# A change to a kernel

A Trainium2 kernel in Tile. Each change is traced through the code before it is run; then its result is given, and at the end why.

## The inputs

From the reference program:

~~~python
kernel_name = 'mk_gnn_resnorm_d1_gnn_r8_a28e6c'
def setup_inputs(seed: int=0):
    np.random.seed(seed)
    _w = jnp.asarray
    def _rec_inputs():
        import jax
        import jax.numpy as jnp
        _gk = jax.random.key(seed)
        x = -0.0005121 + 1.001 * jax.random.normal(jax.random.fold_in(_gk, 1), (6250, 64), jnp.float32)
        src = jax.random.randint(jax.random.fold_in(_gk, 2), (200000,), 0, 6250, jnp.int32)
        dst = jax.random.randint(jax.random.fold_in(_gk, 3), (200000,), 0, 6250, jnp.int32)
        _o = jnp.argsort(dst, stable=True)
        src = src[_o]
        dst = dst[_o]
        edge_attr_32 = 0.000196303 + 1.00016 * jax.random.normal(jax.random.fold_in(_gk, 11), (200000, 32), jnp.float32)
        edge_attr_9 = 1.05584e-05 + 1.00008 * jax.random.normal(jax.random.fold_in(_gk, 12), (200000, 9), jnp.float32)
        node_vec = 0.00452826 + 1.00397 * jax.random.normal(jax.random.fold_in(_gk, 14), (6250,), jnp.float32)
        return (x, src, dst, edge_attr_32, edge_attr_9, node_vec)
    x, src, dst, edge_attr_32, edge_attr_9, node_vec = _rec_inputs()
    def _L0_gnn_setup():
        import jax, jax.numpy as jnp
        import numpy as np
        N = 6250
        E = 100000
        F = 64
        M = 9
        D = 32
        H = 64
        AVG_DEG = E / N
        key = jax.random.key(seed)
        ks = jax.random.split(key, 14)
        features = jax.random.normal(ks[0], (N, F), jnp.float32)
        edge_index = jax.random.randint(ks[1], (2, E), 0, N)
        edge_attr = jax.random.normal(ks[2], (E, D), jnp.float32)
        edge_sh = jax.random.normal(ks[3], (E, M), jnp.float32)
        c_noise = jax.random.normal(ks[4], (N,), jnp.float32)
        W1 = jax.random.normal(ks[5], (D, H), jnp.float32) / np.sqrt(D)
        b1 = jnp.zeros((H,), jnp.float32)
        W2 = jax.random.normal(ks[6], (H, M), jnp.float32) / np.sqrt(H)
        b2 = jnp.zeros((M,), jnp.float32)
        W_tp = jax.random.normal(ks[7], (F, M, F), jnp.float32) / np.sqrt(F * M)
        Wn1 = jax.random.normal(ks[8], (1, H), jnp.float32)
        bn1 = jnp.zeros((H,), jnp.float32)
        Wn2 = jax.random.normal(ks[9], (H, 2 * F), jnp.float32) / np.sqrt(H)
        bn2 = jnp.zeros((2 * F,), jnp.float32)
        return dict(features=features, edge_index=edge_index, edge_attr=edge_attr, edge_sh=edge_sh, c_noise=c_noise, W1=W1, b1=b1, W2=W2, b2=b2, W_tp=W_tp, Wn1=Wn1, bn1=bn1, Wn2=Wn2, bn2=bn2)
    _L0_gnn_all = _L0_gnn_setup()
    _L0_gnn_in = {k: v for k, v in _L0_gnn_all.items() if k in ('W1', 'b1', 'W2', 'b2', 'W_tp', 'Wn1', 'bn1', 'Wn2', 'bn2')}
    del _L0_gnn_all
    return {'x': x, 'src': src, 'dst': dst, 'edge_attr_32': edge_attr_32, 'edge_attr_9': edge_attr_9, 'node_vec': node_vec, 'L0_gnn_W1': _L0_gnn_in['W1'], 'L0_gnn_b1': _L0_gnn_in['b1'], 'L0_gnn_W2': _L0_gnn_in['W2'], 'L0_gnn_b2': _L0_gnn_in['b2'], 'L0_gnn_W_tp': _L0_gnn_in['W_tp'], 'L0_gnn_Wn1': _L0_gnn_in['Wn1'], 'L0_gnn_bn1': _L0_gnn_in['bn1'], 'L0_gnn_Wn2': _L0_gnn_in['Wn2'], 'L0_gnn_bn2': _L0_gnn_in['bn2']}
~~~

## The kernel

This version passes the check below.

~~~python
from contextlib import ExitStack
import concourse.bass as bass
import concourse.tile as tile
from concourse import mybir
from concourse._compat import with_exitstack
F32 = mybir.dt.float32
I32 = mybir.dt.int32
BF16 = mybir.dt.bfloat16
AF = mybir.ActivationFunctionType
ALU = mybir.AluOpType
AX = mybir.AxisListType
P = 128
N, F, M, D, H, E = 6250, 64, 9, 32, 64, 200000
NJ = 49
NPAD = P * NJ
NT = (E + P - 1) // P
KB = 16
NBLK = (NT + KB - 1) // KB
W = 8
WM = W * M
ZT = 8
FB = 2
AHEAD = 6
LB = 2
Q = 3
J = 7
EPS = 1e-5
KH = 8
NROW = NPAD + P
NACC = 4
def rows(ap, n):
    return bass.AP(tensor=ap.tensor, offset=ap.offset, ap=[[0, n]] + [list(s) for s in ap.ap])
def lo_block(g):
    return (g - 1) // 2
def picked(g):
    return Q if g % 2 or g % 8 == 0 else Q - 1
def tiles(g):
    return min(KB, NT - g * KB)
@with_exitstack
def gnn_resnorm_kernel(ctx: ExitStack, tc: tile.TileContext, x, src, dst, dst_row, ea, sh, cn,
                       w1, b1, w2, b2, wtp, wn1, bn1, wn2, bn2, out):
    nc = tc.nc
    consts = ctx.enter_context(tc.tile_pool(name="consts", bufs=1))
    dram = ctx.enter_context(tc.tile_pool(name="dram", bufs=1, space=bass.MemoryType.DRAM))
    src_i = consts.tile([P, NBLK * KB], I32)
    dst_i = consts.tile([P, NBLK * KB], I32)
    w1bd = consts.tile([P, 2 * H], F32)
    b1c = consts.tile([P, 1], F32)
    w2bd = consts.tile([P, 2, M], F32)
    b2r = consts.tile([P, M], F32)
    wtc2 = consts.tile([P, 5, F], F32)
    flag_i = consts.tile([1, 1], I32)
    gam = consts.tile([P, NJ, F], F32)
    xb = consts.tile([P, NJ, F], F32)
    eps = consts.tile([P, 1], F32)
    with ExitStack() as fast:
        loads = fast.enter_context(tc.tile_pool(name="loads", bufs=3))
        work = fast.enter_context(tc.tile_pool(name="work", bufs=2))
        gath = fast.enter_context(tc.tile_pool(name="gath", bufs=AHEAD + 1))
        keep = fast.enter_context(tc.tile_pool(name="keep", bufs=1))
        psum = fast.enter_context(tc.tile_pool(name="psum", bufs=1, space=bass.MemoryType.PSUM))
        late = fast.enter_context(tc.tile_pool(name="late", bufs=2))
        hs, hs_dma = {}, {}
        def gather(g):
            hs[g] = gath.tile([P, KB, F], F32, tag="hs", name=f"hs{g}")
            hs_dma[g] = [nc.gpsimd.indirect_dma_start(
                out=hs[g][:, t - g * KB, :], out_offset=None, in_=x,
                in_offset=bass.IndirectOffsetOnAxis(ap=src_i[:, t:t + 1], axis=0))
                for t in range(g * KB, g * KB + tiles(g) - picked(g))]
        acc = keep.tile([P, NJ, F], F32)
        ident = keep.tile([P, P], F32)
        w2p = keep.tile([P, D], F32)
        b2c = keep.tile([P, 1], F32)
        xs = [keep.tile([P, J, J * F], BF16, name=f"xs{i}") for i in range(3)]
        wi = keep.tile([P, W], F32)
        nf = keep.tile([P, 2 * P], F32)
        lo = keep.tile([P, NBLK], F32)
        nk = keep.tile([P, J], F32)
        li = keep.tile([P, J], F32)
        ones2 = keep.tile([2, P], BF16)
        rel = keep.tile([P, NBLK * KB], F32)
        nid = keep.tile([P, NBLK], F32)
        first_f = keep.tile([KB, NBLK], F32)
        bad = keep.tile([P, 4], F32)
        ext = keep.tile([P, 4], F32)
        C = NBLK * Q
        jl = keep.tile([P, C], F32)
        kd = dram.tile([2, C, P], BF16, name="kd")
        cn_d = dram.tile([P, NJ], F32, name="cn_d")
        cn_v = cn_d.rearrange("p j -> (p j)")
        wn1c = keep.tile([H, 1], F32)
        bn1c = keep.tile([H, 1], F32)
        wn2a = keep.tile([H + 1, 2 * F], F32)
        ht = [keep.tile([H + 1, 4, P], F32, name=f"ht{k}") for k in range(2)]
        def setup_edges(temp):
            nc.vector.memset(w1bd, 0.0)
            nc.vector.memset(w2bd, 0.0)
            nc.sync.dma_start(src_i[:, 0:AHEAD * KB], src[:, 0:AHEAD * KB])
            for q in range(4):
                nc.sync.dma_start(w1bd[q * D:(q + 1) * D, (q % 2) * H:(q % 2 + 1) * H], w1)
            nc.sync.dma_start(src_i[:, AHEAD * KB:], src[:, AHEAD * KB:])
            row_i = temp.tile([1, NBLK * KB], I32)
            nc.scalar.dma_start(row_i, dst[0:1, :])
            first_i = temp.tile([NBLK, KB], I32)
            nc.scalar.dma_start(first_i, dst[0].rearrange("(g k) -> g k", k=KB))
            cn_j = temp.tile([NJ, P], F32)
            nc.scalar.dma_start(cn_j, cn)
            for s in range(2):
                nc.scalar.dma_start(b1c[s * H:(s + 1) * H, :], b1.unsqueeze(1))
            xk = gam.rearrange("p (h l) f -> p h (l f)", h=J)
            x_v = x.rearrange("(p h l) f -> p h (l f)", h=J, l=J)
            for h0, h1 in ((0, 2), (2, 4), (4, 7)):
                nc.scalar.dma_start(xk[:, h0:h1, :], x_v[:, h0:h1, :])
            load(0)
            for s in range(2):
                nc.sync.dma_start(w2bd[s * H:(s + 1) * H, s, :], w2)
            nc.sync.dma_start(dst_i, dst)
            nc.vector.memset(w2p, 0.0)
            nc.vector.memset(b2c, 0.0)
            for s in range(2):
                nc.sync.dma_start(w2p[s * H:(s + 1) * H, s * M:(s + 1) * M], w2)
                for c in range(4):
                    q = c * D + s * M
                    nc.sync.dma_start(b2c[q:q + M, :], b2.unsqueeze(1))
            nc.vector.memset(acc, 0.0)
            for k in range(2):
                nc.vector.memset(ht[k][H:H + 1], 1.0)
            lo_i = temp.tile([P, NBLK], I32)
            nc.gpsimd.iota(lo_i, pattern=[[P, NBLK // 2], [P, 2]], base=-P, channel_multiplier=0)
            n_i = temp.tile([P, 2 * P], I32)
            nc.gpsimd.iota(n_i, pattern=[[1, 2 * P]], base=0, channel_multiplier=0)
            sel_i = temp.tile([KB, P], I32)
            nc.gpsimd.iota(sel_i, pattern=[[1, P]], base=0, channel_multiplier=-W)
            p_i = temp.tile([P, 1], I32)
            nc.gpsimd.iota(p_i, pattern=[[1, 1]], base=0, channel_multiplier=1)
            nk_i = temp.tile([P, J], I32)
            nc.gpsimd.iota(nk_i, pattern=[[P, J]], base=0, channel_multiplier=1)
            for g in range(AHEAD):
                gather(g)
            one = temp.tile([1, 1], F32)
            nc.vector.memset(one, 0.0)
            one_o = temp.tile([1, 1], F32)
            nc.scalar.activation(one_o, one, AF.Silu)
            row_f = temp.tile([1, NBLK * KB], F32)
            nc.scalar.copy(row_f, row_i)
            first_t = temp.tile([NBLK, KB], F32)
            nc.scalar.copy(first_t, first_i)
            nc.vector.memset(ones2, 1.0)
            ones1 = temp.tile([1, P], F32)
            nc.vector.memset(ones1, 1.0)
            nc.vector.memset(eps, EPS)
            nc.vector.tensor_copy(nf, n_i)
            pf = temp.tile([P, 1], F32)
            nc.vector.tensor_copy(pf, p_i)
            nc.vector.tensor_scalar(ident, nf[:, 0:P], pf, None, op0=ALU.is_equal)
            nc.vector.tensor_copy(nk, nk_i)
            nc.vector.tensor_copy(wi, n_i[:, 0:W])
            nc.vector.tensor_copy(li, n_i[:, 0:J])
            s_f = temp.tile([P, NBLK, Q], F32)
            nc.vector.tensor_copy(s_f[:, 0:NBLK - 1, :],
                                  src_i.rearrange("p (g k) -> p g k", k=KB)[:, 0:NBLK - 1, KB - Q:])
            nc.vector.tensor_copy(s_f[:, NBLK - 1, :], src_i[:, NT - Q:NT])
            s_f = s_f.rearrange("p g k -> p (g k)")
            ti = [temp.tile([P, C], I32, name=f"ti{i}") for i in range(2)]
            kp = temp.tile([P, C], F32)
            kh = temp.tile([P, C], F32)
            rest = temp.tile([P, C], F32)
            nc.vector.tensor_scalar(ti[0], s_f, 2675.0, None, op0=ALU.mult)
            nc.vector.tensor_scalar(ti[0], ti[0], 17, None, op0=ALU.logical_shift_right)
            nc.vector.tensor_copy(kp, ti[0])
            nc.vector.scalar_tensor_tensor(rest, kp, -float(J * J), s_f, op0=ALU.mult, op1=ALU.add)
            nc.vector.tensor_scalar(ti[1], rest, 37.0, None, op0=ALU.mult)
            nc.vector.tensor_scalar(ti[1], ti[1], 8, None, op0=ALU.logical_shift_right)
            nc.vector.tensor_scalar(kh, ti[1], float(P), None, op0=ALU.mult)
            for c0 in range(0, C, P):
                n = min(P, C - c0)
                p_kt = psum.tile([P, 2, P], F32, tag=("s", "r", "s")[c0 // P], name=f"p_kt{c0}")
                for i, half in enumerate((kp, kh)):
                    nc.tensor.matmul(p_kt[0:n, i, :], half[:, c0:c0 + n], ident, start=True, stop=True)
                kt = temp.tile([P, 2, P], BF16, name=f"kt{c0}")
                nc.scalar.copy(kt[0:n], p_kt[0:n])
                nc.sync.dma_start(kd[:, c0:c0 + n, :].rearrange("i c e -> c i e"), kt[0:n])
            nc.vector.scalar_tensor_tensor(jl, kh, -float(J) / P, rest, op0=ALU.mult, op1=ALU.add)
            hidden(0)
            p_f = psum.tile([KB, NBLK], F32, tag="r", name="p_f")
            nc.tensor.matmul(p_f, first_t, ident[0:NBLK, 0:NBLK], start=True, stop=True)
            nc.scalar.copy(first_f, p_f)
            rel_v = rel.rearrange("p (a b c) -> p a b c", a=2, b=2)
            dst_v = dst_i.rearrange("p (a b c) -> p a b c", a=2, b=2)
            row_v = row_f.rearrange("p (a b c) -> p a b c", a=2, b=2)
            for a_ in range(2):
                p_b = psum.tile([P, 2, KB * P // 4], F32, tag="p1", name=f"p_b{a_}")
                for b_ in range(2):
                    nc.tensor.matmul(p_b[:, b_, 0:NBLK * KB // 4], ones1, row_v[:, a_, b_, :], start=True, stop=True)
                nc.vector.tensor_sub(rel_v[:, a_], dst_v[:, a_], p_b[:, :, 0:NBLK * KB // 4])
            nc.vector.memset(rel[:, NT:], 0.0)
            if E % P:
                nc.vector.memset(rel[E % P:, NT - 1:NT], 0.0)
            nc.vector.tensor_copy(lo, lo_i)
            sel_a = temp.tile([KB, P], F32)
            nc.vector.tensor_scalar(sel_a, sel_i, -0.5, None, op0=ALU.is_gt)
            sel = temp.tile([KB, P], F32)
            nc.vector.scalar_tensor_tensor(sel, sel_i, W - 0.5, sel_a, op0=ALU.is_lt, op1=ALU.mult)
            pw_i = temp.tile([P, 1], I32)
            nc.vector.tensor_scalar(pw_i, p_i, W - 1, None, op0=ALU.bitwise_and)
            pw = temp.tile([P, 1], F32)
            nc.vector.tensor_copy(pw, pw_i)
            p_nid = psum.tile([P, NBLK], F32, tag="s", name="p_nid")
            nc.tensor.matmul(p_nid, sel, first_f, start=True, stop=True)
            nc.vector.scalar_tensor_tensor(nid, p_nid, pw, lo, op0=ALU.add, op1=ALU.subtract)
            p_cn = psum.tile([P, NJ], F32, tag="r", name="p_cn")
            nc.tensor.matmul(p_cn, cn_j, ident[0:NJ, 0:NJ], start=True, stop=True)
            cn_s = temp.tile([P, NJ], F32)
            nc.scalar.copy(cn_s, p_cn)
            return cn_s
        def setup_nodes(cn_s):
            nc.sync.dma_start(b2r, rows(b2, P))
            for q in range(2):
                n = (M + 1 - q) // 2
                nc.sync.dma_start(wtc2[q * F:(q + 1) * F, 0:n, :], wtp[:, q:M:2, :])
            nc.sync.dma_start(cn_d, cn_s)
            nc.sync.dma_start(wn1c, wn1.rearrange("o h -> h o"))
            nc.sync.dma_start(bn1c, bn1.unsqueeze(1))
            nc.sync.dma_start(wn2a[0:H, :], wn2)
            nc.sync.dma_start(wn2a[H:H + 1, :], bn2.unsqueeze(0))
            gate_load(0)
            nc.sync.dma_start(xb, x.rearrange("(j p) f -> p j f", p=P))
        def split():
            px_ = {}
            def first(h):
                xh = gam[:, h * J:(h + 1) * J, :].rearrange("p l f -> p (l f)")
                px_[h] = psum.tile([P, J * F], F32, tag="pz", name=f"x{h}", bufs=2)
                nc.scalar.copy(px_[h], xh)
                nc.scalar.copy(xs[0][:, h], xh)
                nc.vector.tensor_sub(px_[h], px_[h], xs[0][:, h])
            def second(h):
                nc.scalar.copy(xs[1][:, h], px_[h])
                nc.vector.tensor_sub(xs[2][:, h], px_[h], xs[1][:, h])
            first(0)
            for h in range(J):
                if h + 1 < J:
                    first(h + 1)
                second(h)
                if h == J // 2:
                    keys(0, -1)
        def reach(k):
            if k < 2:
                nc.vector.tensor_reduce(ext[:, k:k + 1], rel, AX.X, (ALU.max, ALU.min)[k])
                return
            at = late.tile([KB, NBLK], F32, tag="at", name="at", bufs=1)
            nc.vector.tensor_sub(at, first_f, lo[0:KB])
            nc.vector.memset(bad, 0.0)
            for i, op in enumerate((ALU.max, ALU.min)):
                nc.vector.tensor_reduce(ext[0:KB, 2 + i:3 + i], at, AX.X, op)
            for i, (n, lim, op) in enumerate(((P, W - 0.5, ALU.is_gt), (P, -0.5, ALU.is_lt),
                                              (KB, 2 * P - W + 0.5, ALU.is_gt), (KB, -0.5, ALU.is_lt))):
                nc.vector.tensor_scalar(bad[0:n, i:i + 1], ext[0:n, i:i + 1], lim, None, op0=op)
            p_bad = psum.tile([1, 4], F32, tag="s", name="p_bad")
            nc.tensor.matmul(p_bad, nf[:, 1:2], bad, start=True, stop=True)
            n_bad = late.tile([1, 1], F32, tag="nb", name="n_bad", bufs=1)
            nc.vector.tensor_reduce(n_bad, p_bad, AX.X, ALU.add)
            nc.vector.tensor_copy(flag_i, n_bad)
        cb = {}
        def gate_load(j0):
            nj = min(4, NJ - j0)
            cb[j0] = loads.tile([H, 4, P], F32, tag="cb", name=f"cb{j0}", bufs=2)
            nc.sync.dma_start(cb[j0][:, :nj].rearrange("h j p -> h (j p)"), rows(cn_v[j0 * P:(j0 + nj) * P], H))
        def gate_hidden(j0):
            nj = min(4, NJ - j0)
            nc.scalar.activation(ht[j0 // 4 % 2][0:H, :nj], cb.pop(j0)[:, :nj], AF.Silu, bias=bn1c, scale=wn1c)
        def gate(j, pe):
            nc.tensor.matmul(pe, ht[j // 4 % 2][:, j % 4], wn2a, start=True, stop=True)
            nc.vector.tensor_scalar(gam[:, j, :], pe[:, 0:F], 1.0, 0.25, op0=ALU.add, op1=ALU.mult)
            nc.vector.tensor_add(xb[:, j, :], xb[:, j, :], pe[:, F:2 * F])
        out_v = out.rearrange("(j p) f -> p j f", p=P)
        def finish(j0, j1):
            finish_nodes(nc, late, eps, acc[:, j0:j1, :], gam[:, j0:j1, :], xb[:, j0:j1, :],
                         out_v[:, j0:j1, :], j0)
        ea_t, sh_t, oh_t, kr_t, st, a, zs = {}, {}, {}, {}, {}, {}, {}
        def load(g):
            n = min(LB, NBLK - g)
            e = loads.tile([P, LB, KB * P // 4], F32, tag="ea", name=f"ea{g}")
            nc.sync.dma_start(e[:, :n, :], ea[g:g + n].rearrange("g p c -> p g c"))
            s = loads.tile([P, LB, KB, M], F32, tag="sh", name=f"sh{g}")
            nc.sync.dma_start(s[:, :n].rearrange("p g k m -> p g (k m)"), sh[g:g + n].rearrange("g p c -> p g c"))
            for i in range(n):
                ea_t[g + i] = e[:, i, :]
                sh_t[g + i] = s[:, i]
        def near(g):
            n = min(LB, NBLK - g)
            o = loads.tile([P, LB * KB, W], F32, tag="oh", name=f"oh{g}")
            nc.vector.tensor_tensor(
                o[:, :n * KB, :], rel[:, g * KB:(g + n) * KB].unsqueeze(2).to_broadcast([P, n * KB, W]),
                wi[:, None, :].to_broadcast([P, n * KB, W]), op=ALU.is_equal)
            for i in range(n):
                oh_t[g + i] = o[:, i * KB:(i + 1) * KB, :]
        def load_keys(g):
            n = min(LB, NBLK - g)
            kr = late.tile([2, LB, Q, P], BF16, tag="kr", name=f"kr{g}")
            nc.sync.dma_start(kr[:, 0:n].rearrange("i g t e -> i (g t) e"), kd[:, g * Q:(g + n) * Q, :])
            for i in range(n):
                kr_t[g + i] = kr[:, i, Q - picked(g + i):, :]
        def hidden(g):
            e = ea_t.pop(g)
            p1 = psum.tile([P, 2, KB * P // 4], F32, tag="p1", name=f"p1_{g}")
            for i in range(2):
                nc.tensor.matmul(p1[:, i, :], w1bd[i * 64:(i + 1) * 64, :], e[i * 64:(i + 1) * 64, :],
                                 start=True, stop=True)
            st[g] = work.tile([P, 2, KB * P // 4], F32, tag="st", name=f"st{g}")
            nc.scalar.activation(st[g], p1, AF.Silu, bias=b1c)
        p2, p2s = {}, {}
        def second(g):
            s = st.pop(g)
            p2[g] = psum.tile([P, 2, 2 * P], F32, tag="s", name=f"p2_{g}")
            for c in range(KB // 4):
                nc.tensor.matmul(p2[g][c * D:(c + 1) * D, 0, :].rearrange("p (i e) -> p i e", i=2), w2p,
                                 s[:, :, c * P:(c + 1) * P], start=True, stop=True)
            p2s[g] = work.tile([P, 2 * P], F32, tag="p2s", name=f"p2s{g}")
            nc.scalar.activation(p2s[g], p2[g][:, 0, :], AF.Identity, bias=b2c)
        def weights(g):
            p, v = p2.pop(g), p2s.pop(g)
            for i in range(2):
                nc.tensor.matmul(p[:, 1, i * P:(i + 1) * P], v[:, i * P:(i + 1) * P], ident, start=True, stop=True)
            sw = p[:, 0, 0:KB * M].rearrange("p (t m) -> p t m", m=M)
            sh = sh_t.pop(g)
            for i in range(2):
                nc.vector.tensor_mul(
                    sw[:, 8 * i:8 * i + 8].rearrange("p (s c) m -> p s c m", s=2),
                    p[:, 1, i * P:(i + 1) * P].rearrange("p (c q) -> p c q", q=D)[:, :, 0:2 * M]
                    .rearrange("p c (s m) -> p s c m", s=2),
                    sh[:, 8 * i:8 * i + 8].rearrange("p (s c) m -> p s c m", s=2))
            a[g] = work.tile([P, KB, M, W], F32, tag="a", name=f"a{g}")
            nc.vector.tensor_mul(a[g], oh_t.pop(g)[:, :, None, :].to_broadcast([P, KB, M, W]),
                                 sw.unsqueeze(3).to_broadcast([P, KB, M, W]))
        hot_k = {}
        def keys(g, j):
            pk = psum.tile([P, Q + 1, P], F32, tag="r", name=f"pk{g}")
            q = picked(g)
            nc.tensor.matmul(pk[:, 0:q, :].rearrange("p t e -> p (t e)"), ones2,
                             kr_t.pop(g).rearrange("i t e -> i (t e)"), start=True, stop=True)
            if 0 <= j < NJ:
                gate(j, pk[:, Q, :])
            hot_k[g] = late.tile([P, Q, J, P], BF16, tag="hot_k", name=f"hot_k{g}")
            nc.vector.tensor_tensor(hot_k[g][:, 0:q], pk[:, 0:q].unsqueeze(2).to_broadcast([P, q, J, P]),
                                    nk[:, None, :, None].to_broadcast([P, q, J, P]), op=ALU.is_equal)
        def pick(g, t):
            q = picked(g)
            if t >= q:
                return
            px = psum.tile([P, J, F], F32, tag="px", name=f"px{g}_{t}", bufs=2)
            for h in range(J):
                for i in range(3):
                    nc.tensor.matmul(px.rearrange("p l f -> p (l f)"), hot_k[g][:, t, h, :],
                                     xs[i][:, h],
                                     start=(h == 0 and i == 0), stop=(h == J - 1 and i == 2))
            xm = late.tile([P, J, F], F32, tag="xm", name=f"xm{g}_{t}")
            c = (g + 1) * Q - q + t
            nc.vector.scalar_tensor_tensor(xm, li.unsqueeze(2).to_broadcast([P, J, F]), jl[:, c:c + 1], px,
                                           op0=ALU.is_equal, op1=ALU.mult)
            nc.vector.tensor_reduce(hs[g][:, tiles(g) - q + t, :], xm.rearrange("p l f -> p f l"), AX.X, ALU.add)
        def sums(g):
            z = zs[g] = work.tile([P, 5, KB, W], F32, tag="zs", name=f"zs{g}")
            if tiles(g) < KB:
                nc.vector.memset(z, 0.0)
            return z
        def windows(g):
            nk = tiles(g)
            hsg, ag = hs.pop(g), a.pop(g)
            z = zs[g] if g in zs else sums(g)
            for k0 in range(0, nk, ZT):
                n = min(ZT, nk - k0)
                pz = psum.tile([P, ZT // 2, M, W], F32, tag="pz", name=f"pz{g}_{k0}", bufs=2)
                for k in range(n):
                    v = k % 2
                    mm = nc.tensor.matmul(pz[v * F:(v + 1) * F, k // 2].rearrange("p m w -> p (m w)"),
                                          hsg[:, k0 + k, :], ag[:, k0 + k].rearrange("p m w -> p (m w)"),
                                          start=True, stop=True)
                    if k0 + k == 0:
                        for d in hs_dma.pop(g)[1:]:
                            tc.add_manual_dep(mm.ins, d.ins.name, mybir.DependencyInfo(
                                mybir.DependencyClass.Sync, mybir.DependencyReason.DATA), reason="rows of the group")
                for v in range(2):
                    for h in range(2):
                        nc.scalar.copy(
                            z[h * F:(h + 1) * F, 0:5 - h, k0 + v:k0 + n:2, :].rearrange("p m k w -> p k m w"),
                            pz[v * F:(v + 1) * F, 0:(n + 1 - v) // 2, h:M:2, :])
        r, hot = {}, {}
        def project(g):
            z = zs.pop(g)
            pr = psum.tile([P, F], F32, tag="r", name=f"pr{g}")
            for c in range(5):
                k = P if c < 4 else F
                nc.tensor.matmul(pr, z[0:k, c].rearrange("p k w -> p (k w)"), wtc2[0:k, c, :],
                                 start=(c == 0), stop=(c == 4))
            r[g] = work.tile([P, F], F32, tag="r", name=f"r{g}")
            nc.scalar.copy(r[g], pr)
            hot[g] = work.tile([P, 2 * P], F32, tag="c", name=f"c{g}")
            nc.vector.tensor_scalar(hot[g], nf, nid[:, g:g + 1], None, op0=ALU.is_equal)
        def place(g):
            c = hot.pop(g)
            kb = lo_block(g)
            js = [j for j in (0, 1) if 0 <= kb + j < NJ]
            pd = psum.tile([P, 2, F], F32, tag="s", name=f"pd{g}")
            rg = r.pop(g)
            for j in js:
                nc.tensor.matmul(pd[:, j, :], c[:, j * P:(j + 1) * P], rg, start=True, stop=True)
            b0, b1_ = kb + js[0], kb + js[-1] + 1
            nc.vector.tensor_add(acc[:, b0:b1_, :], acc[:, b0:b1_, :], pd[:, js[0]:js[-1] + 1, :])
        done = 0
        with tc.manual_schedule(), tc.tile_pool(name="temp", bufs=1) as temp:
            cn_s = setup_edges(temp)
            load_keys(0)
            near(0)
            setup_nodes(cn_s)
            split()
            second(0)
            weights(0)
            hidden(1)
            gate_hidden(0)
            for t in range(Q):
                pick(0, t)
            keys(1, -1)
            for i in range(NBLK):
                if i + AHEAD < NBLK:
                    gather(i + AHEAD)
                if i % LB == 0 and i + LB < NBLK:
                    load(i + LB)
                    near(i + LB)
                    load_keys(i + LB)
                if i % 4 == 2 and i + 2 < NJ:
                    gate_load(i + 2)
                if i > 0:
                    project(i - 1)
                if i > 1:
                    place(i - 2)
                if 3 <= i <= 5:
                    reach(i - 3)
                if i + 2 < NBLK:
                    hidden(i + 2)
                    keys(i + 2, i)
                if i + 1 < NBLK:
                    second(i + 1)
                    pick(i + 1, 0)
                if i < NBLK - 2:
                    windows(i)
                if i % 4 == 3 and i + 1 < NJ:
                    gate_hidden(i + 1)
                if i + 1 < NBLK:
                    weights(i + 1)
                if i == NBLK - 1:
                    place(i - 1)
                ready = max(lo_block(i if i == NBLK - 1 else i - 1), 0)
                while ready - done >= (FB if ready < NJ - 1 else 1):
                    finish(done, min(done + FB, ready))
                    done = min(done + FB, ready)
                if i + 1 < NBLK:
                    pick(i + 1, 1)
                    pick(i + 1, 2)
                if i >= NBLK - 2:
                    windows(i)
                if i == NBLK - 2:
                    sums(i + 1)
            project(NBLK - 1)
            place(NBLK - 1)
            finish(done, NJ)
    bad_n = nc.values_load(flag_i[0:1, 0:1], min_val=0, max_val=4 * P,
                           skip_runtime_bounds_check_because="a count of at most 4 P")
    with tc.If(bad_n > 0):
        general_path(tc, dram, x, dst_row, ea, sh, src_i, dst_i, w1bd, b1c, w2bd, b2r, wtc2,
                     gam, xb, eps, out)
def finish_nodes(nc, work, eps, y, gam, xb, out, tag):
    n = y.shape[1]
    nc.vector.tensor_mul(y, y, gam)
    nc.vector.tensor_add(y, y, xb)
    mean = work.tile([P, n], F32, tag="mean", name=f"mean{tag}")
    nc.vector.tensor_reduce(mean, y, AX.X, ALU.add)
    nc.vector.tensor_scalar(mean, mean, 1.0 / F, None, op0=ALU.mult)
    nc.vector.tensor_sub(y, y, mean.unsqueeze(2).to_broadcast([P, n, F]))
    sq = work.tile([P, n, F], F32, tag="sq", name=f"sq{tag}")
    nc.vector.tensor_mul(sq, y, y)
    var = work.tile([P, n], F32, tag="var", name=f"var{tag}")
    nc.vector.tensor_reduce(var, sq, AX.X, ALU.add)
    nc.scalar.activation(var, var, AF.Sqrt, bias=eps, scale=1.0 / F)
    nc.vector.reciprocal(var, var)
    o = work.tile([P, n, F], F32, tag="o", name=f"o{tag}")
    nc.vector.tensor_mul(o, y, var.unsqueeze(2).to_broadcast([P, n, F]))
    nc.sync.dma_start(out, o)
def general_path(tc, dram, x, dst_row, ea, sh, src_i, dst_i, w1bd, b1c, w2bd, b2r, wtc,
                 gam, xb, eps, out):
    nc = tc.nc
    with ExitStack() as ctx:
        loads = ctx.enter_context(tc.tile_pool(name="g_loads", bufs=2))
        work = ctx.enter_context(tc.tile_pool(name="g_work", bufs=1))
        keep = ctx.enter_context(tc.tile_pool(name="g_keep", bufs=1))
        psum = ctx.enter_context(tc.tile_pool(name="g_psum", bufs=1, space=bass.MemoryType.PSUM))
        jp = keep.tile([P, P], I32)
        nc.gpsimd.iota(jp, pattern=[[1, P]], base=0, channel_multiplier=-1)
        before = keep.tile([P, P], F32)
        nc.vector.tensor_scalar(before, jp, 0.0, None, op0=ALU.is_lt)
        spare_i = keep.tile([P, 1], I32)
        nc.gpsimd.iota(spare_i, pattern=[[1, 1]], base=NPAD, channel_multiplier=1)
        spare = keep.tile([P, 1], F32)
        nc.vector.tensor_copy(spare, spare_i)
        dst_f = keep.tile([P, NBLK * KB], F32)
        nc.vector.tensor_copy(dst_f, dst_i)
        to_spare = keep.tile([P, NBLK * KB], F32)
        nc.vector.tensor_scalar(to_spare, dst_f, -1.0, spare, op0=ALU.mult, op1=ALU.add)
        zero = work.tile([P, NROW * F // P], F32, tag="outer", name="zero")
        nc.vector.memset(zero, 0.0)
        acc = []
        for r in range(NACC):
            a = dram.tile([NROW, F], F32, name=f"acc{r}")
            nc.scalar.dma_start(a.rearrange("(p j) f -> p (j f)", p=P), zero)
            acc.append(a)
        for b in range(NBLK):
            c0 = b * KB
            nk = min(KB, NT - c0)
            ea_t = loads.tile([P, KB * P // 4], F32, tag="ea", name=f"g_ea{b}")
            nc.sync.dma_start(ea_t, ea[b])
            sh_t = loads.tile([P, KB, M], F32, tag="sh", name=f"g_sh{b}")
            nc.sync.dma_start(sh_t, sh[b].rearrange("p (k m) -> p k m", m=M))
            db = loads.tile([P, KB, P], I32, tag="db", name=f"g_db{b}", bufs=1)
            nc.sync.dma_start(db.rearrange("p k e -> p (k e)"), rows(dst_row[b], P))
            st = []
            for i in range(2):
                p1 = psum.tile([P, KB * P // 4], F32, tag="mlp1", name=f"g_p1_{b}_{i}")
                nc.tensor.matmul(p1, w1bd[i * 64:(i + 1) * 64, :], ea_t[i * 64:(i + 1) * 64, :],
                                 start=True, stop=True)
                s = work.tile([P, KB * P // 4], F32, tag=f"st{i}", name=f"g_st{b}_{i}")
                nc.scalar.activation(s, p1, AF.Silu, bias=b1c)
                st.append(s)
            p2 = psum.tile([P, KB, M], F32, tag="mlp2", name=f"g_p2_{b}")
            for i in range(2):
                for c in range(KB // 4):
                    nc.tensor.matmul(p2.rearrange("p (i s c) m -> p i s c m", i=2, s=2)[:, i, :, c, :],
                                     st[i][:, c * P:(c + 1) * P], w2bd,
                                     start=True, stop=True)
            sw = work.tile([P, KB, M], F32, tag="sw", name=f"g_sw{b}")
            nc.vector.tensor_add(sw, p2, b2r[:, None, :].to_broadcast([P, KB, M]))
            nc.vector.tensor_mul(sw, sw, sh_t)
            same = work.tile([P, KB, P], F32, tag="same", name=f"g_same{b}")
            nc.vector.tensor_tensor(same, db, dst_i[:, c0:c0 + KB].unsqueeze(2).to_broadcast([P, KB, P]),
                                    op=ALU.is_equal)
            earlier = work.tile([P, KB, P], F32, tag="earlier", name=f"g_earlier{b}")
            nc.vector.tensor_mul(earlier, same, before[:, None, :].to_broadcast([P, KB, P]))
            cnt = work.tile([P, KB], F32, tag="cnt", name=f"g_cnt{b}")
            nc.vector.tensor_reduce(cnt, earlier, AX.X, ALU.max)
            off = work.tile([P, KB], F32, tag="off", name=f"g_off{b}")
            nc.vector.tensor_mul(off, cnt, to_spare[:, c0:c0 + KB])
            row = work.tile([P, KB], I32, tag="row", name=f"g_row{b}", bufs=2)
            nc.vector.tensor_add(row, off, dst_f[:, c0:c0 + KB])
            for h0 in range(0, nk, KH):
                i = (c0 + h0) // KH
                kh = min(KH, nk - h0)
                hsi = loads.tile([P, KH, F], F32, tag="hs", name=f"g_hs{i}")
                for k in range(kh):
                    t = c0 + h0 + k
                    nc.gpsimd.indirect_dma_start(
                        out=hsi[:, k, :], out_offset=None, in_=x,
                        in_offset=bass.IndirectOffsetOnAxis(ap=src_i[:, t:t + 1], axis=0))
                u = work.tile([P, KH, M, F], F32, tag="outer", name=f"g_u{i}")
                for k in range(0, kh, 4):
                    n = min(4, kh - k)
                    nc.vector.tensor_mul(
                        u[:, k:k + n],
                        hsi[:, k:k + n, None, :].to_broadcast([P, n, M, F]),
                        sw[:, h0 + k:h0 + k + n, :].unsqueeze(3).to_broadcast([P, n, M, F]))
                pm = psum.tile([P, KH, F], F32, tag="pm", name=f"g_pm{i}", bufs=2)
                for k in range(kh):
                    pz = psum.tile([P, 8, P], F32, tag="pz", name=f"g_pz{i}_{k}", bufs=2)
                    for c in range(4):
                        nc.tensor.matmul(pz[:, c, :], u[:, k, 2 * c:2 * c + 2, :], same[:, h0 + k, :],
                                         start=True, stop=True)
                    nc.tensor.matmul(pz[0:F, 4, :], u[:, k, M - 1, :], same[:, h0 + k, :],
                                     start=True, stop=True)
                    z = work.tile([P, 5, P], F32, tag="z", name=f"g_z{i}_{k}", bufs=2)
                    nc.scalar.copy(z[:, 0:4, :], pz[:, 0:4, :])
                    nc.vector.tensor_copy(z[0:F, 4, :], pz[0:F, 4, :])
                    for c in range(4):
                        nc.tensor.matmul(pm[:, k, :], z[:, c, :], wtc[:, c, :], start=(c == 0), stop=False)
                    nc.tensor.matmul(pm[:, k, :], z[0:F, 4, :], wtc[0:F, 4, :], start=False, stop=True)
                msg = work.tile([P, KH, F], F32, tag="msg", name=f"g_msg{i}", bufs=2)
                nc.scalar.copy(msg[:, :kh, :], pm[:, :kh, :])
                for k in range(kh):
                    nc.gpsimd.indirect_dma_start(
                        out=acc[k % NACC], in_=msg[:, k, :], in_offset=None,
                        out_offset=bass.IndirectOffsetOnAxis(ap=row[:, h0 + k:h0 + k + 1], axis=0),
                        compute_op=ALU.add)
        JC = 7
        out_v = out.rearrange("(j p) f -> p j f", p=P)
        acc_v = [a[0:NPAD, :].rearrange("(j p) f -> p j f", p=P) for a in acc]
        for j0 in range(0, NJ, JC):
            js = slice(j0, j0 + JC)
            a = [work.tile([P, JC, F], F32, tag=f"a{r}", name=f"g_a{r}_{j0}") for r in range(NACC)]
            for r in range(NACC):
                (nc.sync if r % 2 == 0 else nc.scalar).dma_start(a[r], acc_v[r][:, js, :])
            nc.vector.tensor_add(a[0], a[0], a[1])
            nc.vector.tensor_add(a[2], a[2], a[3])
            nc.vector.tensor_add(a[0], a[0], a[2])
            finish_nodes(nc, work, eps, a[0], gam[:, js, :], xb[:, js, :], out_v[:, js, :], f"g{j0}")
_INS = ['x', 'src', 'dst', 'dst_row', 'ea', 'sh', 'cn', 'w1', 'b1', 'w2', 'b2', 'wtp',
        'wn1', 'bn1', 'wn2', 'bn2']
def kernel(x, src, dst, edge_attr_32, edge_attr_9, node_vec, L0_gnn_W1, L0_gnn_b1, L0_gnn_W2,
           L0_gnn_b2, L0_gnn_W_tp, L0_gnn_Wn1, L0_gnn_bn1, L0_gnn_Wn2, L0_gnn_bn2):
    import numpy as np
    import concourse.bacc as bacc
    from concourse.bass_utils import run_bass_kernel_spmd as run
    def padded(a, n, fill=0):
        a = np.asarray(a)
        p = np.full((n,) + a.shape[1:], fill, a.dtype)
        p[:a.shape[0]] = a
        return p
    ne = NBLK * KB * P
    dst_p = padded(dst, ne, N)
    lay = {
        'x': padded(x, NPAD),
        'src': padded(src, ne).reshape(-1, P).T,
        'dst': dst_p.reshape(-1, P).T,
        'dst_row': dst_p.reshape(NBLK, KB * P),
        'ea': padded(edge_attr_32, ne).reshape(NBLK, 4, KB * P // 4, D).transpose(0, 1, 3, 2)
              .reshape(NBLK, 4 * D, KB * P // 4),
        'sh': padded(edge_attr_9, ne).reshape(NBLK, KB, P, M).transpose(0, 2, 1, 3)
              .reshape(NBLK, P, KB * M),
        'cn': padded(node_vec, NPAD).reshape(P, NJ).T,
        'w1': L0_gnn_W1, 'b1': L0_gnn_b1, 'w2': L0_gnn_W2, 'b2': L0_gnn_b2, 'wtp': L0_gnn_W_tp,
        'wn1': L0_gnn_Wn1, 'bn1': L0_gnn_bn1, 'wn2': L0_gnn_Wn2, 'bn2': L0_gnn_bn2,
    }
    nc = bacc.Bacc("TRN2", target_bir_lowering=False, num_devices=1)
    arrays, args = {}, []
    for name in _INS:
        a = np.ascontiguousarray(lay[name])
        arrays[f"in_{name}_dram"] = a
        args.append(nc.dram_tensor(f"in_{name}_dram", a.shape, mybir.dt.from_np(a.dtype),
                                   kind="ExternalInput").ap())
    args.append(nc.dram_tensor("out_dram", (NPAD, F), F32, kind="ExternalOutput").ap())
    with tile.TileContext(nc) as tc:
        gnn_resnorm_kernel(tc, *args)
    r = run(nc, [arrays], core_ids=[0])
    return r.results[0]["out_dram"][:N]
~~~

## The check

Each version is built for the chip and then run in the instruction-level simulator with its race detector on. The run must end, and the outputs must be finite and agree with the reference within bounds. A version can fail by a data race, a semaphore race, a deadlock, NaN or inf, wrong values, a read of memory that it has not written, or a refusal by the build. The simulator fills memory that was never written with NaN and refuses most reads of bytes that still belong to an earlier tile. Tile gives a tile its slot at its first write; tiles of one tag take their slots in the order in which the code first writes them, while other ready work may be reordered; a deadlock over slots is found when the kernel is built. The race detector takes semaphore waits and drains, with what follows from them, as order. Queue order serves between TensorE's matmuls and transposes, except in the row-tile case below; on another engine it does not order a compute instruction's write after an earlier compute instruction's read, whatever the distance. It also counts as data races, when nothing orders them, two engines on one PSUM bank and 32-partition quadrant, reads included; two matmuls from different row tiles of one tiling mode into one bank and quadrant; and two Pool instructions in which different Q7 cores both read or both write the same 16 partitions, the cores being counted from each operand's start partition. A wait on an engine's compute instruction covers its earlier compute instructions. Most reads of SBUF or PSUM bytes last written under another tensor's name are refused, padding included.

## Change 1, to the kernel above

~~~diff
--- before.py
+++ after.py
@@ -24,6 +24,8 @@
 LB = 2
 Q = 3
 J = 7
+SPG = range(7, NBLK, 6)
+SPR = 22
 EPS = 1e-5
 KH = 8
 NROW = NPAD + P
@@ -66,7 +68,17 @@
             hs_dma[g] = [nc.gpsimd.indirect_dma_start(
                 out=hs[g][:, t - g * KB, :], out_offset=None, in_=x,
                 in_offset=bass.IndirectOffsetOnAxis(ap=src_i[:, t:t + 1], axis=0))
-                for t in range(g * KB, g * KB + tiles(g) - picked(g))]
+                for t in range(g * KB + (g in SPG), g * KB + tiles(g) - picked(g))]
+        src_r = keep.tile([len(SPG), P], I32)
+        def load_rows(g, e0):
+            for e in range(e0, min(e0 + SPR, P), 8):
+                n = min(8, min(e0 + SPR, P) - e)
+                _, vs = nc.values_load_multi_w_load_instructions(
+                    src_r[SPG.index(g):SPG.index(g) + 1, e:e + n], engines=[mybir.EngineType.SP],
+                    min_val=0, max_val=NPAD - 1,
+                    skip_runtime_bounds_check_because="src is below N, as for the gathers")
+                for k in range(n):
+                    nc.sync.dma_start(hs[g][e + k:e + k + 1, 0, :], x[bass.ds(vs[k], 1), :])
         acc = keep.tile([P, NJ, F], F32)
         ident = keep.tile([P, P], F32)
         w2p = keep.tile([P, D], F32)
@@ -92,9 +104,9 @@
         bn1c = keep.tile([H, 1], F32)
         wn2a = keep.tile([H + 1, 2 * F], F32)
         ht = [keep.tile([H + 1, 4, P], F32, name=f"ht{k}") for k in range(2)]
-        def setup_edges(temp):
-            nc.vector.memset(w1bd, 0.0)
-            nc.vector.memset(w2bd, 0.0)
+        def setup(temp):
+            for t in (w1bd, w2bd, w2p, b2c):
+                nc.vector.memset(t, 0.0)
             nc.sync.dma_start(src_i[:, 0:AHEAD * KB], src[:, 0:AHEAD * KB])
             for q in range(4):
                 nc.sync.dma_start(w1bd[q * D:(q + 1) * D, (q % 2) * H:(q % 2 + 1) * H], w1)
@@ -113,18 +125,8 @@
                 nc.scalar.dma_start(xk[:, h0:h1, :], x_v[:, h0:h1, :])
             load(0)
             for s in range(2):
-                nc.sync.dma_start(w2bd[s * H:(s + 1) * H, s, :], w2)
+                nc.sync.dma_start(w2p[s * H:(s + 1) * H, s * M:(s + 1) * M], w2)
             nc.sync.dma_start(dst_i, dst)
-            nc.vector.memset(w2p, 0.0)
-            nc.vector.memset(b2c, 0.0)
-            for s in range(2):
-                nc.sync.dma_start(w2p[s * H:(s + 1) * H, s * M:(s + 1) * M], w2)
-                for c in range(4):
-                    q = c * D + s * M
-                    nc.sync.dma_start(b2c[q:q + M, :], b2.unsqueeze(1))
-            nc.vector.memset(acc, 0.0)
-            for k in range(2):
-                nc.vector.memset(ht[k][H:H + 1], 1.0)
             lo_i = temp.tile([P, NBLK], I32)
             nc.gpsimd.iota(lo_i, pattern=[[P, NBLK // 2], [P, 2]], base=-P, channel_multiplier=0)
             n_i = temp.tile([P, 2 * P], I32)
@@ -145,14 +147,17 @@
             nc.scalar.copy(row_f, row_i)
             first_t = temp.tile([NBLK, KB], F32)
             nc.scalar.copy(first_t, first_i)
+            nc.vector.tensor_copy(nf, n_i)
+            pf = temp.tile([P, 1], F32)
+            nc.vector.tensor_copy(pf, p_i)
+            nc.vector.tensor_scalar(ident, nf[:, 0:P], pf, None, op0=ALU.is_equal)
+            nc.vector.memset(acc, 0.0)
+            for k in range(2):
+                nc.vector.memset(ht[k][H:H + 1], 1.0)
             nc.vector.memset(ones2, 1.0)
             ones1 = temp.tile([1, P], F32)
             nc.vector.memset(ones1, 1.0)
             nc.vector.memset(eps, EPS)
-            nc.vector.tensor_copy(nf, n_i)
-            pf = temp.tile([P, 1], F32)
-            nc.vector.tensor_copy(pf, p_i)
-            nc.vector.tensor_scalar(ident, nf[:, 0:P], pf, None, op0=ALU.is_equal)
             nc.vector.tensor_copy(nk, nk_i)
             nc.vector.tensor_copy(wi, n_i[:, 0:W])
             nc.vector.tensor_copy(li, n_i[:, 0:J])
@@ -182,67 +187,92 @@
                 nc.sync.dma_start(kd[:, c0:c0 + n, :].rearrange("i c e -> c i e"), kt[0:n])
             nc.vector.scalar_tensor_tensor(jl, kh, -float(J) / P, rest, op0=ALU.mult, op1=ALU.add)
             hidden(0)
-            p_f = psum.tile([KB, NBLK], F32, tag="r", name="p_f")
-            nc.tensor.matmul(p_f, first_t, ident[0:NBLK, 0:NBLK], start=True, stop=True)
-            nc.scalar.copy(first_f, p_f)
+            load_keys(0)
+            for c in range(KB // 4):
+                for s in range(2):
+                    q = c * D + s * M
+                    nc.sync.dma_start(b2c[q:q + M, :], b2.unsqueeze(1))
             rel_v = rel.rearrange("p (a b c) -> p a b c", a=2, b=2)
             dst_v = dst_i.rearrange("p (a b c) -> p a b c", a=2, b=2)
             row_v = row_f.rearrange("p (a b c) -> p a b c", a=2, b=2)
-            for a_ in range(2):
+            def base(a_):
                 p_b = psum.tile([P, 2, KB * P // 4], F32, tag="p1", name=f"p_b{a_}")
                 for b_ in range(2):
                     nc.tensor.matmul(p_b[:, b_, 0:NBLK * KB // 4], ones1, row_v[:, a_, b_, :], start=True, stop=True)
                 nc.vector.tensor_sub(rel_v[:, a_], dst_v[:, a_], p_b[:, :, 0:NBLK * KB // 4])
-            nc.vector.memset(rel[:, NT:], 0.0)
-            if E % P:
-                nc.vector.memset(rel[E % P:, NT - 1:NT], 0.0)
-            nc.vector.tensor_copy(lo, lo_i)
-            sel_a = temp.tile([KB, P], F32)
-            nc.vector.tensor_scalar(sel_a, sel_i, -0.5, None, op0=ALU.is_gt)
-            sel = temp.tile([KB, P], F32)
-            nc.vector.scalar_tensor_tensor(sel, sel_i, W - 0.5, sel_a, op0=ALU.is_lt, op1=ALU.mult)
-            pw_i = temp.tile([P, 1], I32)
-            nc.vector.tensor_scalar(pw_i, p_i, W - 1, None, op0=ALU.bitwise_and)
-            pw = temp.tile([P, 1], F32)
-            nc.vector.tensor_copy(pw, pw_i)
-            p_nid = psum.tile([P, NBLK], F32, tag="s", name="p_nid")
-            nc.tensor.matmul(p_nid, sel, first_f, start=True, stop=True)
-            nc.vector.scalar_tensor_tensor(nid, p_nid, pw, lo, op0=ALU.add, op1=ALU.subtract)
-            p_cn = psum.tile([P, NJ], F32, tag="r", name="p_cn")
-            nc.tensor.matmul(p_cn, cn_j, ident[0:NJ, 0:NJ], start=True, stop=True)
-            cn_s = temp.tile([P, NJ], F32)
-            nc.scalar.copy(cn_s, p_cn)
-            return cn_s
-        def setup_nodes(cn_s):
-            nc.sync.dma_start(b2r, rows(b2, P))
-            for q in range(2):
-                n = (M + 1 - q) // 2
-                nc.sync.dma_start(wtc2[q * F:(q + 1) * F, 0:n, :], wtp[:, q:M:2, :])
-            nc.sync.dma_start(cn_d, cn_s)
-            nc.sync.dma_start(wn1c, wn1.rearrange("o h -> h o"))
-            nc.sync.dma_start(bn1c, bn1.unsqueeze(1))
-            nc.sync.dma_start(wn2a[0:H, :], wn2)
-            nc.sync.dma_start(wn2a[H:H + 1, :], bn2.unsqueeze(0))
-            gate_load(0)
-            nc.sync.dma_start(xb, x.rearrange("(j p) f -> p j f", p=P))
-        def split():
+            def ids():
+                nc.vector.tensor_copy(lo, lo_i)
+                sel_a = temp.tile([KB, P], F32)
+                nc.vector.tensor_scalar(sel_a, sel_i, -0.5, None, op0=ALU.is_gt)
+                sel = temp.tile([KB, P], F32)
+                nc.vector.scalar_tensor_tensor(sel, sel_i, W - 0.5, sel_a, op0=ALU.is_lt, op1=ALU.mult)
+                pw_i = temp.tile([P, 1], I32)
+                nc.vector.tensor_scalar(pw_i, p_i, W - 1, None, op0=ALU.bitwise_and)
+                pw = temp.tile([P, 1], F32)
+                nc.vector.tensor_copy(pw, pw_i)
+                p_nid = psum.tile([P, NBLK], F32, tag="s", name="p_nid")
+                nc.tensor.matmul(p_nid, sel, first_f, start=True, stop=True)
+                nc.vector.scalar_tensor_tensor(nid, p_nid, pw, lo, op0=ALU.add, op1=ALU.subtract)
+            def between(h):
+                if h == 0:
+                    p_f = psum.tile([KB, NBLK], F32, tag="s", name="p_f")
+                    nc.tensor.matmul(p_f, first_t, ident[0:NBLK, 0:NBLK], start=True, stop=True)
+                    nc.scalar.copy(first_f, p_f)
+                elif h == 1:
+                    keys(0, -1)
+                elif h == 2:
+                    base(0)
+                elif h == 3:
+                    p_cn = psum.tile([P, NJ], F32, tag="s", name="p_cn")
+                    nc.tensor.matmul(p_cn, cn_j, ident[0:NJ, 0:NJ], start=True, stop=True)
+                    cn_s = temp.tile([P, NJ], F32)
+                    nc.scalar.copy(cn_s, p_cn)
+                    nc.sync.dma_start(cn_d, cn_s)
+                    nc.sync.dma_start(wn1c, wn1.rearrange("o h -> h o"))
+                    nc.sync.dma_start(bn1c, bn1.unsqueeze(1))
+                    gate_load(0)
+                    nc.sync.dma_start(wn2a[0:H, :], wn2)
+                    nc.sync.dma_start(wn2a[H:H + 1, :], bn2.unsqueeze(0))
+                    for q in range(2):
+                        n = (M + 1 - q) // 2
+                        nc.sync.dma_start(wtc2[q * F:(q + 1) * F, 0:n, :], wtp[:, q:M:2, :])
+                    with nc.allow_non_contiguous_dma(reason="2048 words, once"):
+                        nc.sync.dma_start(src_r, src[:, SPG[0] * KB:NBLK * KB:6 * KB].rearrange("p g -> g p"))
+                    nc.sync.dma_start(xb, x.rearrange("(j p) f -> p j f", p=P))
+                    for s in range(2):
+                        nc.sync.dma_start(w2bd[s * H:(s + 1) * H, s, :], w2)
+                    nc.sync.dma_start(b2r, rows(b2, P))
+                elif h == 4:
+                    base(1)
+                    nc.vector.memset(rel[:, NT:], 0.0)
+                    if E % P:
+                        nc.vector.memset(rel[E % P:, NT - 1:NT], 0.0)
+                elif h == 5:
+                    near(0)
             px_ = {}
             def first(h):
                 xh = gam[:, h * J:(h + 1) * J, :].rearrange("p l f -> p (l f)")
-                px_[h] = psum.tile([P, J * F], F32, tag="pz", name=f"x{h}", bufs=2)
+                px_[h] = psum.tile([P, J * F], F32, tag="px" if h in (2, 3) else "pz", name=f"x{h}", bufs=2)
                 nc.scalar.copy(px_[h], xh)
                 nc.scalar.copy(xs[0][:, h], xh)
                 nc.vector.tensor_sub(px_[h], px_[h], xs[0][:, h])
-            def second(h):
+            first(0)
+            first(1)
+            for h in range(J):
                 nc.scalar.copy(xs[1][:, h], px_[h])
                 nc.vector.tensor_sub(xs[2][:, h], px_[h], xs[1][:, h])
-            first(0)
-            for h in range(J):
-                if h + 1 < J:
-                    first(h + 1)
-                second(h)
-                if h == J // 2:
-                    keys(0, -1)
+                if h + 2 < J:
+                    first(h + 2)
+                between(h)
+            pick(0, 0)
+            second(0)
+            hidden(1)
+            ids()
+            pick(0, 1)
+            weights(0)
+            gate_hidden(0)
+            pick(0, 2)
+            keys(1, -1)
         def reach(k):
             if k < 2:
                 nc.vector.tensor_reduce(ext[:, k:k + 1], rel, AX.X, (ALU.max, ALU.min)[k])
@@ -376,7 +406,7 @@
                                           hsg[:, k0 + k, :], ag[:, k0 + k].rearrange("p m w -> p (m w)"),
                                           start=True, stop=True)
                     if k0 + k == 0:
-                        for d in hs_dma.pop(g)[1:]:
+                        for d in hs_dma.pop(g)[(g not in SPG):]:
                             tc.add_manual_dep(mm.ins, d.ins.name, mybir.DependencyInfo(
                                 mybir.DependencyClass.Sync, mybir.DependencyReason.DATA), reason="rows of the group")
                 for v in range(2):
@@ -408,18 +438,7 @@
             nc.vector.tensor_add(acc[:, b0:b1_, :], acc[:, b0:b1_, :], pd[:, js[0]:js[-1] + 1, :])
         done = 0
         with tc.manual_schedule(), tc.tile_pool(name="temp", bufs=1) as temp:
-            cn_s = setup_edges(temp)
-            load_keys(0)
-            near(0)
-            setup_nodes(cn_s)
-            split()
-            second(0)
-            weights(0)
-            hidden(1)
-            gate_hidden(0)
-            for t in range(Q):
-                pick(0, t)
-            keys(1, -1)
+            setup(temp)
             for i in range(NBLK):
                 if i + AHEAD < NBLK:
                     gather(i + AHEAD)
@@ -429,6 +448,9 @@
                     load_keys(i + LB)
                 if i % 4 == 2 and i + 2 < NJ:
                     gate_load(i + 2)
+                for g in SPG:
+                    if 0 < g - i <= AHEAD:
+                        load_rows(g, (AHEAD - g + i) * SPR)
                 if i > 0:
                     project(i - 1)
                 if i > 1:
~~~

### Trace

1. The diff, hunk by hunk.
- Constants `SPG = range(7, NBLK, 6)` and `SPR = 22`.
- `gather` skips tile 0 for groups in SPG. New `src_r` in `keep`. New `load_rows` reads SP registers from `src_r` and issues one-row sync DMAs into `hs[g][..., 0, :]`.
- `setup_edges` becomes `setup`; memsets of `w2p` and `b2c` move first.
- The `w2bd` load moves later, the `w2p` load takes its place, and the `b2c` loads and `acc`/`ht` memsets move.
- `nf`, `pf` and `ident` are made earlier.
- The rest of setup is restructured: `load_keys(0)` follows the `kd` stores; `base`, `ids` and `between` are helpers; `first` uses PSUM tags `pz` and `px`; `p_f` and `p_cn` change from tag `r` to `s`; `p_nid` keeps `s` but moves; picks are interleaved.
- `windows` slices the manual dependencies by `(g not in SPG)`.
- The driver calls `setup(temp)` only; the loop calls `load_rows`.

2. Counts. NT = 1563 and NBLK = 98. SPG is 7, 13, ..., 97, which is 16 groups. The source slice 112:1568:96 has 16 columns, the first being 7*16 and the last 97*16 = 1552. The shape [16, 128] of `src_r` agrees.

3. Does `load_rows` cover all rows while `hs[g]` exists? For g = 7, `gather(7)` runs at i = 1, and then e0 = 0. i = 2 gives 22, and i = 6 gives 110, where `min(e0 + SPR, P)` stops at 128. Chunks are 8, 8, 6, and last 8, 8, 2. For g = 97 the trips are i = 91 to 96, and `gather(97)` is at i = 91. `windows(g)` pops at i = g. All 128 rows of tile 0 are written before their read.

4. Which waits cover tile 0 of an SPG group? Its first matmul reads `hsg[:, 0, :]`, overlapping the 128 row writes, so the tracked accesses give those waits. `hs_dma` then begins at tile 1, and the slice `[0:]` includes it. For other groups the slice stays `[1:]`. No gather is lost. `hs7` reuses the slot of `hs0`, and `windows(0)` stands before `gather(7)` in code.

5. SBUF total, in bytes per partition, each tile padded to 32:
- consts 39680
- loads 22912
- work 27136
- gath 7*4096 = 28672
- keep 47360, including 512 for `src_r`
- late 20032
- temp 25760

The sum is 211552. The Trainium skill's SBUF page puts the usable size at about 208 KiB. This leaves about 1,200 bytes, and the old total was 211040. The space holds, if narrowly.

6. PSUM banks: `p1` takes 2, `s` 1, `r` 1, `pz` 2, `px` 2, making 8. No new tag appears, and the total is unchanged. With `bufs=1`, tags `s`, `r` and `p1` each have exactly one slot, so the order of lifetimes on each needs a walk.

7. Tags `pz` and `px` in the split. `first(0)` and `first(1)` fill both `pz` slots. After h = 0 is finished, `first(2)` takes `px`; after h = 1, `first(3)` takes the other `px`. `first(4)` follows the end of x0, `first(5)` the end of x1, `first(6)` the end of x4. In code, `pick(0, 0)` takes `px` after x2 and x3 are done. Every release has its accesses earlier in the code.

8. Tag `r`: `p_kt128` is copied out before `keys(0, -1)` at h = 1, and `hot_k[0]` is its last reader before `keys(1, -1)`. Tag `p1`: `hidden(0)` is followed by its activation, `base(0)` by its subtract, `base(1)` likewise, then `hidden(1)`. Both tags are sequential.

9. Tag `s`, in code order. `p_kt0` and `p_kt256` are copied to `kt`. `p_f` at h = 0 is copied to `first_f`. `p_cn` at h = 3 is copied to `cn_s`. Then `second(0)` writes `p2[0] = psum.tile([P, 2, 2 * P], F32, tag="s", ...)`, half 0 of the bank. Next come `hidden(1)` and `ids()`, and `ids` has `p_nid = psum.tile([P, NBLK], F32, tag="s", name="p_nid")`, first written by `nc.tensor.matmul(p_nid, sel, first_f, ...)`. Is `p2_0` finished by that point?

10. It is not. `second` only stores `p2[g]`. `weights(0)`, called after `ids()` and `pick(0, 1)`, does `p, v = p2.pop(g), p2s.pop(g)`, writes `p[:, 1, ...]` with two matmuls and multiplies through `sw = p[:, 0, ...]` on the Vector engine. Those accesses belong to `p2_0`, so its release needs them.

11. The cycle: the `p_nid` matmul waits for the only `s` slot; the slot waits for the release of `p2_0`; the release waits for the matmuls and multiplies of `weights(0)`. Those matmuls follow the `p_nid` matmul on TensorE under `tc.manual_schedule()`. Could the order of first writes turn round? `p2_0` is written first in code and tiles of one tag keep code order, so `p_nid` cannot take the slot ahead. The code before the change wrote and consumed `p_nid` inside `setup_edges`, before `second(0)`, so no such overlap existed.

12. Does the steady loop have the same overlap? `place(i - 2)` and `reach(2)` use `s` before `second(i + 1)`. Between it and `weights(i + 1)` only `px`, `pz` and SBUF work appears. The final `place(i - 1)` comes when no `p2` is open. Only setup is affected.

13. Moved writers: `w2p` and `b2c` are zeroed, then loaded before `second(0)`. `first_f` and `lo` precede the `nid` computation. `rel` is complete by h = 4, before `near(0)` at h = 5. `w2bd` and `b2r` serve only the general path. `ones2` is set before `keys(0, -1)`. No unwritten read results.

14. Register loads of up to 8 values on SP: the body of `values_load_multi_w_load_instructions` is not printed, so nothing is concluded from it.

15. Weighing: the single-slot cycle on tag `s` between `p2_0` and `p_nid` depends on no input and no timing, and is met at slot allocation. The forecast is a deadlock found when the kernel is built, before any simulated access can race.

Verdict before the run: it deadlocks (chance of passing: 3 in 100).

### Result

The version deadlocked.

~~~text
DeadlockException: Deadlock detected!
Tile p_nid_601 (needed by I-602, InstMatmult from kernel.py::214) is waiting for a slot of tag 's' of pool 'psum' (bufs=1); all of that tag's slots are held by p2_0_580.
Tile hs7_843 (needed by I-897, InstDMACopy from kernel.py::81) is waiting for a slot of tag 'hs' of pool 'gath' (bufs=7); all of that tag's slots are held by hs0_159, hs1_199, hs2_239, hs3_282, hs4_322, hs5_365, hs6_665.
If the tiles on a line above must be live at the same time, raise bufs= for their tag or give some of them another tag.
  line 658, in kernel: with tile.TileContext(nc) as tc:
~~~

## Trying a fix

Step 11 found this fault: p_nid_601, needed by I-602, waits for the one slot of tag s, held by p2_0_580 until weights(0). The hs7_843 line follows, since windows(0) never frees hs0_159. A repair must finish p_nid before second(0) opens p2_0.

~~~diff
--- before.py
+++ after.py
@@ -266,7 +266,7 @@
                 between(h)
             pick(0, 0)
+            ids()
             second(0)
             hidden(1)
-            ids()
             pick(0, 1)
             weights(0)
~~~

With ids() first, p_nid takes tag s after p_cn has been copied out and is read into nid before second(0) writes p2_0. Its inputs first_f, sel_i, p_i and lo_i are all written by then, and no space is added. The remaining risk is a second fault that the build stopped short of, most likely in the register loads and one-row DMAs of load_rows. Chance of passing: 85 in 100.

The patched version passed the check.

The run confirms that, with `ids()` ahead of `second(0)`, the build ends and the whole check passes, though the patched version was not run on a chip. The patch cures the fault and keeps every part of the change. It gives up only the place of the `ids()` work behind `second(0)` and `hidden(1)`. By the code, calling `ids()` after `weights(0)` would also end the cycle; no run tested that. So the try's sentence that a repair must finish `p_nid` before `second(0)` is too strict: it is enough that the two lifetimes on the slot do not overlap.

## Why change 1 failed

The deciding rule is Tile's slot allocation: a tile takes its slot at its first write, and tiles of one tag are first written in code order. With `bufs=1`, the first write of the next tile of the tag waits for the last access of the present one, so that last access must not itself have to wait for that first write. Here the queue order of TensorE under `tc.manual_schedule()` makes it wait. Before the change, `setup_edges` wrote and read `p_nid` before `second(0)` was called, so the two lifetimes never overlapped.

On a chip. The build stops while the instructions are being ordered, so no program exists and nothing reaches a chip.

The trace in hindsight. The forecast was right, by the real cause. Steps 9 to 11 decided it. The SBUF sum recounts to 211552 bytes, the PSUM banks to 8, SPG to 16 groups and the last `load_rows` trip to 8, 8, 2. Step 12's claim that only setup overlaps agrees with the patched version, which touches nothing in the loop.

Step 14 left the body of `values_load_multi_w_load_instructions` open because it is not printed. The patched version keeps those register loads and the `src_r` path and passes, which settles that doubt and the narrow SBUF space for this check. The trace named no second fault, and the run showed none.

To carry over. When setup code is interleaved anew under a manual schedule, list for each single-slot PSUM tag the first write and last access of every tile in the new code order, following tiles kept in a dictionary to the call that pops them. Where another tile of the tag is first written in between, there is a deadlock if, by queue order or by data, an access still owed to the earlier tile comes only after that write.
